# A change to a kernel

A Trainium2 kernel in Tile. Each change is traced through the code before it is run; then its result is given, and at the end why.

## The inputs

From the reference program:

~~~python
kernel_name = 'mk_macaron_d1_jaxref_r8_473f1d'
~~~

The reference program's inputs, by name, type and shape:

~~~text
L0_attn_x: float32 [8, 512, 128]
L0_attn_Wq: float32 [128, 1024]
L0_attn_Wk: float32 [128, 1024]
L0_attn_Wv: float32 [128, 1024]
L0_attn_Wb: float32 [128, 8]
L0_attn_Wa: float32 [128, 8]
L0_attn_Wo: float32 [1024, 128]
L0_attn_ln1_w: float32 [128]
L0_attn_ln1_b: float32 [128]
L0_attn_ln2_w: float32 [128]
L0_attn_ln2_b: float32 [128]
L0_attn_W1: float32 [128, 512]
L0_attn_b1: float32 [512]
L0_attn_W2: float32 [512, 128]
L0_attn_b2: float32 [128]
L0_ffn_w1_w: float32 [512, 128]
L0_ffn_w1_s: float32 [512]
L0_ffn_w2_w: float32 [512, 128]
L0_ffn_w2_s: float32 [512]
L0_ffn_h1_w: float32 [512, 512]
L0_ffn_h1_s: float32 [512]
L0_ffn_h2_w: float32 [512, 512]
L0_ffn_h2_s: float32 [512]
L0_ffn_w3_w: float32 [128, 512]
L0_ffn_w3_s: float32 [128]
~~~

## The kernel

This version passes the check below. Parts that the changes do not touch are left out, as marked.

~~~python
from contextlib import ExitStack
import concourse.bass as bass
import concourse.tile as tile
from concourse import mybir
from concourse.masks import make_identity
from concourse._compat import with_exitstack
F32 = mybir.dt.float32
F16 = mybir.dt.float16
I32 = mybir.dt.int32
AF = mybir.ActivationFunctionType
ALU = mybir.AluOpType
PSUM = bass.MemoryType.PSUM
DRAM = bass.MemoryType.DRAM
P = 128
NB, T, D = 8, 512, 128
V_S1, V_S2, V_H1, V_H2, V_L1W, V_L1B, V_L2W, V_L2B, V_B1 = 0, 4, 8, 12, 16, 17, 18, 19, 20
NVEC = 24
# ... lines 18 to 27 stand in the diff
class Ctx:
    pass
def bc4(ap):
    return ap.unsqueeze(2).to_broadcast([P, 4, P])
def flat(t):
    return t.rearrange("p a b -> p (a b)")
class Kern:
    def __init__(self, nc, tc, ctx, A, C, fast):
        self.nc, self.tc, self.A, self.C, self.fast = nc, tc, A, C, fast
        self.BF = BF_FAST if fast else BF_GEN
        ent = ctx.enter_context
        sfx = "f" if fast else "g"
        self.wp = wp = ent(tc.tile_pool(name="wp" + sfx, bufs=1))
        self.small = ent(tc.tile_pool(name="sm" + sfx, bufs=self.BF["small"]))
        self.pp = ent(tc.tile_pool(name="pp" + sfx, bufs=1, space=PSUM))
        self.dp = ent(tc.tile_pool(name="dp" + sfx, bufs=1, space=DRAM))
        self.x1d = [self.dp.tile([T, D], F32, tag=f"x1d{b}", name=f"x1d{b}") for b in range(NB)]
        self.zd = [self.dp.tile([T, D], F32, tag=f"zd{b}", name=f"zd{b}") for b in range(NB)]
        self.z2d = [self.dp.tile([T, D], F32, tag=f"z2d{b}", name=f"z2d{b}") for b in range(NB)]
        with tc.tile_pool(name="st" + sfx, bufs=2) as stage:
            self.load_weights(wp, stage)
        self.pk = ent(tc.tile_pool(name="pk" + sfx, bufs=1))
        dball = wp.tile([P, 2 * NDB, 4, P], F16, tag="dball", name="dball")
# ... lines 51 to 56 stand in the diff
        return self.pk.tile(shape or [P, 4, P], F16, tag=tag, name=name or tag, bufs=self.BF[tag])
    def ps(self, kind, name, shape=None):
        return self.pp.tile(shape or [P, 4, P], F32, tag="p" + kind, name=name, bufs=PSB[kind])
    def split16(self, src, hi, lo, scale, ehi, elo):
        nc = self.nc
        if ehi is nc.scalar:
            nc.scalar.activation(hi, src, AF.Copy, scale=scale)
        else:
            ehi.tensor_scalar(hi, src, scale, 0.0, ALU.mult, ALU.add)
        if scale == 1.0:
            elo.tensor_tensor(lo, src, hi, ALU.subtract)
        else:
            nc.vector.scalar_tensor_tensor(lo, src, scale, hi, ALU.mult, ALU.subtract)
    def load_weights(self, wp, stage):
        nc, A, C = self.nc, self.A, self.C
        def stg(ap, n):
            st = stage.tile([P, 2048], F32, tag="stage", name="stage")
# ... lines 74 to 78 left out
        self.F = {}
        for i, (n, ap, w) in enumerate((("w1", A["w1"], 512), ("w2", A["w2"], 512), ("h1", kpo("h1"), 2048),
                                        ("h2", kpo("h2"), 2048), ("w3", kpo("w3"), 512))):
            t = wp.tile([P, w], dt, tag="F" + n, name="F" + n)
# ... lines 83 to 91 left out
        def pair(n, ap, w):
            hi = wp.tile([P, w], F16, tag=n + "h", name=n + "h")
# ... lines 94 to 96 left out
        self.Wk = pair("Wk", A["Wk"], 1024)
        self.Wq = pair("Wq", A["Wq"], 1024)
        self.Wv = pair("Wv", A["Wv"], 1024)
        self.A1 = pair("W1", A["W1"], 512)
        self.A2 = tuple(t.rearrange("p (k o) -> p k o", k=4) for t in pair("W2", kpo("W2"), 512))
# ... lines 102 to 111 left out
        hs = HS if self.fast else 1.0
        self.sc = wp.tile([P, 12], F32, tag="sc", name="sc")
        vec = C.vec
        nc.vector.tensor_scalar(self.sc[:, 0:4], vec[:, V_S2 : V_S2 + 4], hs, None, ALU.mult)
        nc.vector.tensor_scalar(self.sc[:, 4:12], vec[:, V_H1 : V_H1 + 8], 1.0 / hs, None, ALU.mult)
        self.w3b = wp.tile([P, P], F32, tag="w3b", name="w3b")
# ... lines 118 to 121 left out
    def mm(self, ps, terms):
        seq = []
        for (wh, wl), (xh, xl) in terms:
            seq.append((wh, xh))
            if xl is not None:
                seq.append((wh, xl))
            if wl is not None:
                seq.append((wl, xh))
        for i, (w, x) in enumerate(seq):
            self.nc.tensor.matmul(ps, w, x, start=(i == 0), stop=(i == len(seq) - 1))
    def rsqrt(self, out, var, n, eps, tag, pool_eng):
        nc, small = self.nc, self.small
        h = small.tile([P, n], F32, tag=tag + "h", name="rs_h")
# ... lines 135 to 142 stand in the diff
                nc.gpsimd.tensor_tensor(u, y, y, ALU.mult)
                nc.gpsimd.tensor_tensor(u, u, h, ALU.mult)
                nc.gpsimd.tensor_scalar(u, u, -1.0, 1.5, ALU.mult, ALU.add)
# ... lines 146 to 244 stand in the diff
        yield
    def f_ln(self, f):
        f.z = self.t32("a", "fz")
        yield from self.layernorm(f.x, f.z)
    def f1_ln(self, f):
        f.x = self.t32("fx", "x")
        f.dst = self.x1d[f.b]
        self.nc.sync.dma_start(f.x, self.tok(self.A["x"][f.b]))
        yield
        yield from self.f_ln(f)
    def f2_ln(self, f):
        nc, b = self.nc, f.b
        f.dst = self.A["out"][b]
        z2 = self.t32("a", "z2f")
        nc.sync.dma_start(z2, self.tok(self.z2d[b]))
        x1 = f.x = self.t32("fx", "x1f")
        nc.sync.dma_start(x1, self.tok(self.x1d[b]))
        yield
        f.n = self.t32("a", "n2")
        yield from self.layernorm(z2, f.n)
        nc.gpsimd.tensor_tensor(x1, x1, z2, ALU.add)
# ... lines 266 to 308 stand in the diff
        nc, C, vec = self.nc, self.C, self.C.vec
        p = self.to_T(S.n32, "B")
        yield
        nT = self.t32("a", "nT", [P, 512])
# ... lines 313 to 356 stand in the diff
        for i, (n, w) in enumerate(seq):
# ... lines 358 to 407 stand in the diff
            if h % 2 == 1:
# ... lines 409 to 419 stand in the diff
        )
# ... lines 421 to 432 stand in the diff
        nc.vector.tensor_tensor_scan(flat(gam), flat(azB), flat(gam), 0.0, ALU.mult, ALU.add)
        yield
        pG = self.ps(kind, "pG")
        yield from self.prod_T(pG, G.kT, G.kT)
# ... lines 437 to 463 stand in the diff
                    yield
                nc.gpsimd.tensor_tensor(G.qg, t32, G.gB, ALU.mult)
            else:
# ... lines 467 to 518 stand in the diff
        g0 = c * 8 + hg * 4
        for i in range(4):
            bs = slice(32 * i, 32 * i + 32)
            nc.sync.dma_start(Db[bs, :, bs], S.dd[g0 : g0 + 4, i, :, :].rearrange("h s t -> s h t"))
            nc.sync.dma_start(Dt[bs, :, bs], S.ddt[g0 : g0 + 4, i, :, :].rearrange("h s t -> s h t"))
# ... lines 524 to 533 stand in the diff
            pz = self.ps("T", "pz")
# ... lines 535 to 547 stand in the diff
            yield
    def stage_V(self, S, c):
        nc = self.nc
        for hg in range(2):
            ps = self.proj(S, c, hg, self.Wv)
# ... lines 553 to 571 stand in the diff
        nc.scalar.copy(R16, v)
        yield
        py = self.ps(f"L{hg}", "py")
        for h in range(4):
            nc.tensor.matmul(py[:, h, :], G.Z[:, h, :], R16[:, h, :], start=True, stop=True)
        yield
        Y0 = self.t16("Y0")
        nc.scalar.copy(Y0, py)
        yield
        pe = self.ps(f"L{hg}", "pe")
        for h in range(4):
            nc.tensor.matmul(pe[:, h, :], G.Lh[:, h, :], Y0[:, h, :], start=True, stop=False)
            nc.tensor.matmul(pe[:, h, :], G.Ll[:, h, :], Y0[:, h, :], start=False, stop=True)
        yield
        r16 = self.t16("r16")
        nc.vector.tensor_tensor(r16, v, pe, ALU.subtract)
# ... lines 588 to 633 stand in the diff
def run_all(*gens):
# ... lines 635 to 759 stand in the diff
    C = Ctx()
# ... lines 761 to 766 stand in the diff
        program(Kern(nc, tc, c2, A, C, True))
def layout(inp):
    import numpy as np
    g = lambda n: np.asarray(inp["L0_attn_" + n])
    f = lambda n: np.asarray(inp["L0_ffn_" + n])
    cols = lambda a: a.reshape(-1, P).T
    vec = np.concatenate(
        [cols(f("w1_s")), cols(f("w2_s")), cols(f("h1_s")), cols(f("h2_s")),
         cols(g("ln1_w")), cols(g("ln1_b")), cols(g("ln2_w")), cols(g("ln2_b")), cols(g("b1"))], axis=1)
    rows = np.stack([f("w3_s"), g("b2")])
    a = {"x": g("x"), "Wq": g("Wq"), "Wk": g("Wk"), "Wv": g("Wv"), "Wb": g("Wb"), "Wa": g("Wa"), "Wo": g("Wo"),
# ... lines 778 to 780 left out
def kernel(**inputs):
# ... lines 782 to 785 left out
    arrays, A = {}, {}
    for k, v in layout(inputs).items():
        arrays["in_" + k] = v
        A[k] = nc.dram_tensor("in_" + k, v.shape, mybir.dt.from_np(v.dtype), kind="ExternalInput").ap()
    A["out"] = nc.dram_tensor("out_0", (NB, T, D), F32, kind="ExternalOutput").ap()
# ... lines 791 to 794 left out
~~~

## The check

Each version is built for the chip and then run in the instruction-level simulator with its race detector on. The run must end, and the outputs must be finite and agree with the reference within bounds. A version can fail by a data race, a semaphore race, a deadlock, NaN or inf, wrong values, a read of memory that it has not written, or a refusal by the build. The simulator fills memory that was never written with NaN and refuses most reads of bytes that still belong to an earlier tile. Tile gives a tile its slot at its first write; tiles of one tag take their slots in the order in which the code first writes them, while other ready work may be reordered; a deadlock over slots is found when the kernel is built. The race detector takes semaphore waits and drains, with what follows from them, as order. Queue order serves between TensorE's matmuls and transposes, except in the row-tile case below; on another engine it does not order a compute instruction's write after an earlier compute instruction's read, whatever the distance. It also counts as data races, when nothing orders them, two engines on one PSUM bank and 32-partition quadrant, reads included; two matmuls from different row tiles of one tiling mode into one bank and quadrant; and two Pool instructions in which different Q7 cores both read or both write the same 16 partitions, the cores being counted from each operand's start partition. A wait on an engine's compute instruction covers its earlier compute instructions. Most reads of SBUF or PSUM bytes last written under another tensor's name are refused, padding included.

## Change 1, to the kernel above

~~~diff
--- before.py
+++ after.py
@@ -18,10 +18,10 @@
 WS = 256.0
 HS = 16.0
 NDB = 2
-KN = dict(qsq="act", ksq="act", rs="dve", qg="pool", gp="fp16", fhi="pool")
+KN = dict(qsq="act", ksq="act", rs="dve", qg="pool", gp="fp16", fhi="pool", flo="dve", npe=False, ype=False)
 BF_FAST = dict(n=2, bp=2, qk=6, a=3, bcB=2, gam=2, kT=1, L=2, kTh=3, kTl=3, v=2, N=1, Zt=2, Za=2, R16=2, Y0=2, r16=1,
-               YI=2, S=3, zs=1, PT=8, Lh=8, Ll=8, Kt=6, kg=6, qg=6, gc=6, Z=4,
-               fx=2, ft=3, fh=8, fl=8, small=2, dr=3)
+               LT=1, Dm=2, DT=1, Dtmp=1, Y=2, S=3, zs=1, PT=8, Lh=8, Ll=8, Kt=6, kg=6, qg=6, gc=6, Z=4,
+               fx=2, ft=2, fh=8, fl=8, small=2, dr=3)
 BF_GEN = dict(BF_FAST)
 PSB = dict(F=3, L0=1, L1=1, B=2, T=1)
 TCARGS = {"schedule_with_timeline_sim": True}
@@ -51,6 +51,15 @@
         nc.gpsimd.memset(dball, 0.0)
         self.dbs = [(dball[:, 2 * i], dball[:, 2 * i + 1]) for i in range(NDB)]
         self.cnt = 0
+        self.group, self.before = None, []
+    def act(self, out, src, func, **kw):
+        ins = self.nc.scalar.activation(out, src, func, **kw).ins
+        if func != self.group:
+            self.group, self.before, self.now = func, getattr(self, "now", []), []
+        self.now.append(ins)
+        for i in self.before:
+            self.tc.add_manual_dep(ins, i.name, mybir.DependencyInfo(mybir.DependencyClass.NoSync, mybir.DependencyReason.DATA),
+                                   reason="one table at a time")
     def t32(self, tag, name=None, shape=None):
         return self.pk.tile(shape or [P, 4, P], F32, tag=tag, name=name or tag, bufs=self.BF[tag])
     def t16(self, tag, name=None, shape=None):
@@ -135,8 +144,10 @@
         u = small.tile([P, n], F32, tag=tag + "u", name="rs_u")
         y = small.tile([P, n], F32, tag=tag + "y", name="rs_y")
         nc.vector.tensor_scalar(h, var, 0.5, 0.5 * eps, ALU.mult, ALU.add)
+        yield
         magic = float(0x5F3759DF - (1 << 22))
         nc.vector.tensor_scalar(y.bitcast(I32), h.bitcast(I32), -0.5, magic, ALU.mult, ALU.add)
+        yield
         for it in range(3):
             o = out if it == 2 else y
             if pool_eng:
@@ -146,99 +157,124 @@
                 nc.gpsimd.tensor_tensor(o, u, y, ALU.mult)
             else:
                 nc.vector.tensor_tensor(u, y, y, ALU.mult)
+                yield
                 nc.vector.scalar_tensor_tensor(u, u, -1.0, h, ALU.mult, ALU.mult)
+                yield
                 nc.vector.scalar_tensor_tensor(o, u, 1.5, y, ALU.add, ALU.mult)
+            yield
     def layernorm(self, src, dst):
         nc, small = self.nc, self.small
         st = small.tile([P, 4, 6], F32, tag="ln_st", name="ln_st")
         mv = small.tile([P, 4, 2], F32, tag="ln_mv", name="ln_mv")
         for c in range(4):
             nc.vector.bn_stats(st[:, c, :], src[:, c, :])
+        yield
         for c in range(4):
             nc.vector.bn_aggr(mv[:, c, :], st[:, c, :])
+        yield
         rs = small.tile([P, 4], F32, tag="ln_rs", name="ln_rs")
-        self.rsqrt(rs, mv[:, :, 1], 4, 1e-5, "ln", False)
-        yield
+        yield from self.rsqrt(rs, mv[:, :, 1], 4, 1e-5, "ln", False)
         for c in range(4):
             nc.gpsimd.tensor_scalar(dst[:, c, :], src[:, c, :], mv[:, c, 0:1], rs[:, c : c + 1], ALU.subtract, ALU.mult)
         yield
     def tok(self, d):
         return d.rearrange("(c p) d -> p c d", p=P)
-    def hidden(self, src, scale):
-        nc = self.nc
-        if not self.fast:
-            return (src,)
-        hi = self.t16("fh", shape=[P, 512])
-        lo = self.t16("fl", shape=[P, 512])
-        e = {"pool": nc.gpsimd, "dve": nc.vector, "act": nc.scalar}[KN["fhi"]]
-        self.split16(src, hi, lo, scale, e, nc.vector)
-        return hi, lo
-    def hid32(self):
-        return self.t32("ft" if self.fast else "fh", "hf", [P, 512])
     def to_T(self, z, kind):
         p = self.ps(kind, "zT")
         for c in range(4):
             self.nc.tensor.transpose(p[:, c, :], z[:, c, :], self.C.ident)
         return flat(p)
+    def split(self, f, dst, n, scale):
+        nc = self.nc
+        for _ in range(n):
+            src = f.act.pop(0)
+            if not self.fast:
+                dst.append((src,))
+                yield
+                continue
+            hi, lo = self.t16("fh", shape=[P, 512]), self.t16("fl", shape=[P, 512])
+            if KN["fhi"] == "act":
+                nc.scalar.activation(hi, src, AF.Copy, scale=scale)
+            else:
+                nc.gpsimd.tensor_scalar(hi, src, scale, 0.0, ALU.mult, ALU.add)
+            dst.append((hi, lo))
+            yield
+            if KN["flo"] == "pool" and scale == 1.0:
+                nc.gpsimd.tensor_tensor(lo, src, hi, ALU.subtract)
+            elif scale == 1.0:
+                nc.vector.tensor_tensor(lo, src, hi, ALU.subtract)
+            else:
+                nc.vector.scalar_tensor_tensor(lo, src, scale, hi, ALU.mult, ALU.subtract)
+            yield
     def f_T(self, f):
-        nc = self.nc
-        p = self.to_T(f.z, "F")
-        yield
+        f.ps.append(self.to_T(f.z, "F"))
+        yield
+    def f_T_act(self, f):
+        p = f.ps.pop(0)
         if self.fast:
-            zh = self.t16("fh", "fzh", [P, 512])
-            zl = self.t16("fl", "fzl", [P, 512])
-            nc.scalar.copy(zh, p)
-            nc.vector.tensor_tensor(zl, p, zh, ALU.subtract)
+            zh, zl = self.t16("fh", "fzh", [P, 512]), self.t16("fl", "fzl", [P, 512])
             f.zT = (zh, zl)
+            self.nc.scalar.copy(zh, p)
+            yield
+            self.nc.vector.tensor_tensor(zl, p, zh, ALU.subtract)
         else:
             z32 = self.hid32()
-            nc.scalar.copy(z32, p)
             f.zT = (z32,)
-        yield
+            self.nc.scalar.copy(z32, p)
+        yield
+    def hid32(self):
+        return self.t32("ft" if self.fast else "fh", "hf", [P, 512])
     def f_gate(self, f):
-        nc, F, vec = self.nc, self.F, self.C.vec
-        f.hs = []
         for j in range(4):
             fs = slice(j * P, (j + 1) * P)
             pa, pb = flat(self.ps("F", "pa")), flat(self.ps("F", "pb"))
-            for w, pp in ((F["w1"], pa), (F["w2"], pb)):
+            f.ps.append((pa, pb))
+            for w, pp in ((self.F["w1"], pa), (self.F["w2"], pb)):
                 for i, x in enumerate(f.zT):
-                    nc.tensor.matmul(pp, w[:, fs], x, start=(i == 0), stop=(i == len(f.zT) - 1))
-            yield
+                    self.nc.tensor.matmul(pp, w[:, fs], x, start=(i == 0), stop=(i == len(f.zT) - 1))
+            yield
+    def f_gate_act(self, f):
+        nc = self.nc
+        for j in range(4):
+            pa, pb = f.ps.pop(0)
             si = self.t32("ft", "si", [P, 512])
-            nc.scalar.activation(si, pa, AF.Silu, scale=vec[:, V_S1 + j : V_S1 + j + 1])
+            self.act(si, pa, AF.Silu, scale=self.C.vec[:, V_S1 + j : V_S1 + j + 1])
+            yield
             hf = self.hid32()
+            f.act.append(hf)
             nc.vector.scalar_tensor_tensor(hf, pb, self.sc[:, j : j + 1], si, ALU.mult, ALU.mult)
             yield
-            f.hs.append(self.hidden(hf, 1.0))
-            yield
-    def f_h(self, f):
-        nc, F = self.nc, self.F
-        hs = f.hs
-        for w, o in ((F["h1"], 4), (F["h2"], 8)):
-            nh = []
-            for j in range(4):
-                pa = flat(self.ps("F", "pa"))
-                for k in range(4):
-                    for i, x in enumerate(hs[k]):
-                        nc.tensor.matmul(pa, w[:, k, j * P : (j + 1) * P], x, start=(k == 0 and i == 0),
-                                         stop=(k == 3 and i == len(hs[k]) - 1))
+    def f_h(self, f, l):
+        w, hs = self.F[("h1", "h2")[l]], f.lay[l]
+        for j in range(4):
+            pa = flat(self.ps("F", "pa"))
+            f.ps.append(pa)
+            for k in range(4):
+                for i, x in enumerate(hs[k]):
+                    self.nc.tensor.matmul(pa, w[:, k, j * P : (j + 1) * P], x, start=(k == 0 and i == 0),
+                                          stop=(k == 3 and i == len(hs[k]) - 1))
                 yield
-                hf = self.hid32()
-                nc.scalar.activation(hf, pa, AF.Gelu, scale=self.sc[:, o + j : o + j + 1])
-                yield
-                nh.append(self.hidden(hf, HS))
-                yield
-            hs = nh
+    def f_h_act(self, f, l):
+        for j in range(4):
+            hf = self.hid32()
+            f.act.append(hf)
+            o = 4 + 4 * l + j
+            self.act(hf, f.ps.pop(0), AF.Gelu, scale=self.sc[:, o : o + 1])
+            yield
+    def f_o(self, f):
+        hs = f.lay[2]
         po = self.ps("F", "po")
+        f.ps.append(po)
         for c in range(4):
             for k in range(4):
                 for i, x in enumerate(hs[k]):
-                    nc.tensor.matmul(po[:, c, :], x[:, c * P : (c + 1) * P], F["w3"][:, k, :], start=(k == 0 and i == 0),
-                                     stop=(k == 3 and i == len(hs[k]) - 1))
-            yield
+                    self.nc.tensor.matmul(po[:, c, :], x[:, c * P : (c + 1) * P], self.F["w3"][:, k, :],
+                                          start=(k == 0 and i == 0), stop=(k == 3 and i == len(hs[k]) - 1))
+            yield
+    def f_o_act(self, f):
+        nc = self.nc
         tmp = self.t32("ft", "fo")
-        nc.vector.tensor_tensor(tmp, po, self.w3b.unsqueeze(1).to_broadcast([P, 4, P]), ALU.mult)
+        nc.vector.tensor_tensor(tmp, f.ps.pop(0), self.w3b.unsqueeze(1).to_broadcast([P, 4, P]), ALU.mult)
         yield
         nc.gpsimd.tensor_tensor(f.x, f.x, tmp, ALU.add)
         nc.sync.dma_start(self.tok(f.dst), f.x)
@@ -266,43 +302,51 @@
         nc.gpsimd.tensor_tensor(x1, x1, self.b2b.unsqueeze(1).to_broadcast([P, 4, P]), ALU.add)
         yield
     def f2_w(self, f):
-        nc, vec = self.nc, self.C.vec
-        p = self.to_T(f.n, "F")
-        yield
-        nT = self.t32("ft", "nT", [P, 512])
-        nc.scalar.activation(nT, p, AF.Identity, bias=vec[:, V_L2B : V_L2B + 1], scale=vec[:, V_L2W : V_L2W + 1])
-        nh = self.t16("n16", "n2h", [P, 512]) if not self.fast else self.t16("fh", "n2h", [P, 512])
-        nl = self.t16("n16", "n2l", [P, 512]) if not self.fast else self.t16("fl", "n2l", [P, 512])
-        self.split16(nT, nh, nl, 1.0, nc.vector, nc.vector)
-        yield
-        hs = []
+        f.ps.append(self.to_T(f.n, "F"))
+        yield
         for j in range(4):
             pa = flat(self.ps("F", "pa"))
-            self.mm(pa, [(sl(self.A1, ALL, slice(j * P, (j + 1) * P)), (nh, nl))])
-            yield
+            f.ps.append(pa)
+            self.mm(pa, [(sl(self.A1, ALL, slice(j * P, (j + 1) * P)), f.n16)])
+            yield
+        po = self.ps("F", "po")
+        f.ps.append(po)
+        for c in range(4):
+            self.mm(po[:, c, :], [(sl(f.w[k], ALL, slice(c * P, (c + 1) * P)), sl(self.A2, ALL, k, ALL)) for k in range(4)])
+            yield
+    def f2_w_act(self, f):
+        nc, vec = self.nc, self.C.vec
+        nT = self.t32("ft", "nT", [P, 512])
+        nc.scalar.activation(nT, f.ps.pop(0), AF.Identity, bias=vec[:, V_L2B : V_L2B + 1], scale=vec[:, V_L2W : V_L2W + 1])
+        f.act.append(nT)
+        yield
+        for j in range(4):
             hf = self.t32("ft", "hf", [P, 512])
-            nc.scalar.activation(hf, pa, AF.Gelu, bias=vec[:, V_B1 + j : V_B1 + j + 1], scale=1.0 / WS)
-            yield
-            hi = self.t16("n16" if not self.fast else "fh", "a1h", [P, 512])
-            lo = self.t16("n16" if not self.fast else "fl", "a1l", [P, 512])
-            e = {"pool": nc.gpsimd, "dve": nc.vector, "act": nc.scalar}[KN["fhi"]]
-            self.split16(hf, hi, lo, HS, e, nc.vector)
-            hs.append((hi, lo))
-            yield
-        po = self.ps("F", "po")
-        for c in range(4):
-            self.mm(po[:, c, :], [(sl(hs[k], ALL, slice(c * P, (c + 1) * P)), sl(self.A2, ALL, k, ALL)) for k in range(4)])
-            yield
-        nc.vector.scalar_tensor_tensor(f.x, po, 1.0 / (WS * HS), f.x, ALU.mult, ALU.add)
-        yield
+            f.act.append(hf)
+            self.act(hf, f.ps.pop(0), AF.Gelu, bias=vec[:, V_B1 + j : V_B1 + j + 1], scale=1.0 / WS)
+            yield
+        nc.vector.scalar_tensor_tensor(f.x, f.ps.pop(0), 1.0 / (WS * HS), f.x, ALU.mult, ALU.add)
+        yield
+    def f2_w_split(self, f):
+        nc = self.nc
+        nT = f.act.pop(0)
+        nh, nl = self.t16("fh", "n2h", [P, 512]), self.t16("fl", "n2l", [P, 512])
+        f.n16 = (nh, nl)
+        nc.gpsimd.tensor_scalar(nh, nT, 1.0, 0.0, ALU.mult, ALU.add)
+        yield
+        nc.vector.tensor_tensor(nl, nT, nh, ALU.subtract)
+        yield
+        yield from self.split(f, f.w, 4, HS)
     def stage_A1(self, S):
         nc = self.nc
         b = S.b
         x1 = self.t32("a", "x1")
         nc.sync.dma_start(x1, self.tok(self.x1d[b]))
+        yield
         z = self.t32("a", "z")
         yield from self.layernorm(x1, z)
         nc.sync.dma_start(self.tok(self.zd[b]), z)
+        yield
         S.n32 = self.t32("a", "n")
         yield from self.layernorm(z, S.n32)
     def stage_A2(self, S):
@@ -313,44 +357,44 @@
         nc.scalar.activation(nT, p, AF.Identity, bias=vec[:, V_L1B : V_L1B + 1], scale=vec[:, V_L1W : V_L1W + 1])
         nhl = self.t16("n", "nhl", [P, 2, 512])
         nh, nl = nhl[:, 0], nhl[:, 1]
+        S.n = (nh, nl)
+        yield
         self.split16(nT, nh, nl, 1.0, nc.gpsimd, nc.gpsimd)
-        S.n = (nh, nl)
         yield
         pl = self.ps("B", "pl", [40, 512])
         self.mm(pl, [(self.Wg, S.n)])
         yield
         sg = self.t32("a", "sg", [40, 4, P])
         nc.scalar.activation(flat(sg), pl, AF.Tanh, scale=0.5 / WS)
+        yield
         nc.vector.tensor_scalar(sg, sg, 0.5, 0.5, ALU.mult, ALU.add)
         yield
         az = self.t32("a", "az", [40, 4, P])
         g = self.t32("a", "g", [40, 4, P])
         R = slice(32, 40)
-        nc.gpsimd.memset(g[R], 0.0)
+        nc.vector.memset(g[R], 0.0)
         nc.vector.tensor_copy(az[R], sg[R])
         nc.vector.tensor_copy(g[R, :, 0:1], sg[R, :, 0:1])
-        nc.gpsimd.memset(az[R, :, 0:1], 0.0)
-        yield
+        nc.vector.memset(az[R, :, 0:1], 0.0)
         nc.vector.tensor_tensor_scan(flat(g[R]), flat(az[R]), flat(g[R]), 0.0, ALU.mult, ALU.add)
         dt = lambda n, sh, dt: self.dp.tile(sh, dt, tag=n, name=n, bufs=self.BF["dr"])
         S.azd = dt("azd", [4, 8, P], F32)
         S.gd = dt("gd", [4, 8, P], F32)
         nc.sync.dma_start(S.azd.rearrange("c h t -> h c t"), az[R])
         nc.sync.dma_start(S.gd.rearrange("c h t -> h c t"), g[R])
+        yield
         pbt = self.ps("B", "pbt", [P, 4, 8])
         for c in range(4):
             nc.tensor.transpose(pbt[:, c, :], sg[0:8, c, :], C.ident[0:8, 0:8])
         yield
         S.bp = self.t32("bp", shape=[P, 4, 8])
         nc.vector.tensor_copy(S.bp, pbt)
-        S.ld = dt("ld", [32, 4, 32, 32], F32)
+        S.ld = dt("ld", [32, 4, 32, 32], F16)
         S.dd = dt("dd", [32, 4, 32, 32], F16)
         S.ddt = dt("ddt", [32, 4, 32, 32], F16)
-        S.G, S.raw, S.St = {}, {}, {}
-        S.b2 = S.inv = False
         yield
     def proj(self, S, c, hg, W):
-        ps = flat(self.ps("B", "pproj"))
+        ps = flat(self.ps("F", "pproj"))
         ts = slice(c * P, (c + 1) * P)
         hs = slice(hg * 512, (hg + 1) * 512)
         seq = [(S.n[0], W[0]), (S.n[0], W[1]), (S.n[1], W[0])]
@@ -358,50 +402,53 @@
             self.nc.tensor.matmul(ps, n[:, ts], w[:, hs], start=(i == 0), stop=(i == 2))
         return ps
     def stage_B1(self, S, c, hg):
+        raw = S.raw[c, hg] = []
+        for W in (self.Wk, self.Wq):
+            ps = self.proj(S, c, hg, W)
+            yield
+            s = self.t32("qk")
+            raw.append(s)
+            self.act(flat(s), ps, AF.Silu, scale=1.0 / WS)
+            yield
+    def stage_B1n(self, S, c):
         nc, small = self.nc, self.small
-        ss = small.tile([P, 2, 4], F32, tag="ss", name="ss")
-        rn = small.tile([P, 2, 4], F32, tag="rn", name="rn")
-        raw = []
-        for j, W in ((0, self.Wk), (1, self.Wq)):
-            ps = self.proj(S, c, hg, W)
-            yield
-            s = self.t32("qk")
-            nc.scalar.activation(flat(s), ps, AF.Silu, scale=1.0 / WS)
-            yield
+        raw = S.raw[c, 0] + S.raw[c, 1]
+        ss = small.tile([P, 4, 4], F32, tag="ss", name="ss")
+        rn = small.tile([P, 4, 4], F32, tag="rn", name="rn")
+        for j in range(4):
             for h in range(4):
                 junk = small.tile([P, P], F16, tag="junk", name="junk", bufs=1)
                 acc = ss[:, j, h : h + 1]
-                if KN["ksq" if j == 0 else "qsq"] == "act":
-                    nc.scalar.activation(junk, s[:, h, :], AF.Square, accum_out=acc)
+                s = raw[j][:, h, :]
+                if KN["ksq" if j % 2 == 0 else "qsq"] == "act":
+                    nc.scalar.activation(junk, s, AF.Square, accum_out=acc)
                 else:
-                    nc.vector.tensor_tensor_reduce(junk, s[:, h, :], s[:, h, :], 1.0, 0.0, ALU.mult, ALU.add, acc)
+                    nc.vector.tensor_tensor_reduce(junk, s, s, 1.0, 0.0, ALU.mult, ALU.add, acc)
                 if h % 2 == 1:
                     yield
-            raw.append(s)
-        self.rsqrt(flat(rn), flat(ss), 8, 1e-6, "l2", KN["rs"] == "pool")
-        yield
-        for j in range(2):
+        yield from self.rsqrt(flat(rn), flat(ss), 16, 1e-6, "l2", KN["rs"] == "pool")
+        for j in range(4):
             nc.gpsimd.tensor_tensor(raw[j], raw[j], bc4(rn[:, j, :]), ALU.mult)
             yield
-        S.raw[c, hg] = raw
     def heads_T(self, src, kind):
         ps = self.ps(kind, "pkT")
         for h in range(4):
             self.nc.tensor.transpose(ps[:, h, :], src[:, h, :], self.C.ident)
         return ps
-    def pair_T(self, ps):
+    def pair_T(self, ps, G, name):
         nc = self.nc
         if KN["gp"] == "fp16":
             th, tl = self.t16("kTh"), self.t16("kTl")
+            setattr(G, name, (th, tl))
             nc.scalar.copy(th, ps)
             yield
             nc.vector.tensor_tensor(tl, ps, th, ALU.subtract)
             yield
-            return th, tl
-        t32 = self.t32("kT")
-        nc.scalar.copy(t32, ps)
-        yield
-        return t32, None
+        else:
+            t32 = self.t32("kT")
+            setattr(G, name, (t32, None))
+            nc.scalar.copy(t32, ps)
+            yield
     def prod_T(self, ps, x, y):
         for h in range(4):
             self.mm(ps[:, h, :], [(sl(x, ALL, h, ALL), sl(y, ALL, h, ALL))])
@@ -409,11 +456,12 @@
                 yield
     def stage_B2k(self, S, c, hg, kind="B"):
         nc = self.nc
-        G = S.G[c, hg] = Ctx()
+        G = S.G[c, hg]
         h0 = hg * 4
         kn = S.raw[c, hg][0]
         azB = self.t32("bcB", "azB")
         nc.sync.dma_start(azB, S.azd[c : c + 1, h0 : h0 + 4, :].to_broadcast([P, 4, P]))
+        yield
         G.gam = gam = self.t32("gam")
         nc.gpsimd.affine_select(
             gam, bc4(S.bp[:, c, h0 : h0 + 4]), [[0, 4], [-1, P]], ALU.is_equal, 0.0, base=0, channel_multiplier=1
@@ -421,12 +469,14 @@
         yield
         ps = self.heads_T(kn, kind)
         yield
-        G.kT = yield from self.pair_T(ps)
+        yield from self.pair_T(ps, G, "kT")
         if c > 0:
             G.gB = self.t32("bcB", "gB")
             nc.sync.dma_start(G.gB, S.gd[c : c + 1, h0 : h0 + 4, :].to_broadcast([P, 4, P]))
+            yield
             G.kg = self.t32("kg")
             nc.vector.tensor_tensor(G.kg, ps, G.gB, ALU.mult)
+            yield
             G.gc = self.t32("gc", shape=[P, 4])
             nc.gpsimd.tensor_copy(G.gc, G.gB[:, :, 127])
             yield
@@ -437,27 +487,28 @@
         G.L = L = self.t32("L")
         nc.vector.tensor_tensor(L, pG, gam, ALU.mult)
         yield
+        nc.gpsimd.affine_select(L, L, [[0, 4], [-1, P]], ALU.not_equal, 1.0, base=0, channel_multiplier=1)
+        yield
+        G.Lh = self.t16("Lh")
+        nc.scalar.copy(G.Lh, L)
+        yield
         for i in range(4):
             bs = slice(32 * i, 32 * i + 32)
             nc.sync.dma_start(
-                S.ld[c * 8 + h0 : c * 8 + h0 + 4, i, :, :].rearrange("h s t -> s h t"), L[bs, :, bs]
+                S.ld[c * 8 + h0 : c * 8 + h0 + 4, i, :, :].rearrange("h s t -> s h t"), G.Lh[bs, :, bs]
             )
-        nc.gpsimd.affine_select(L, L, [[0, 4], [-1, P]], ALU.not_equal, 1.0, base=0, channel_multiplier=1)
-        yield
-        if c == 3 and hg == 1:
-            S.b2 = True
+        yield
     def stage_B2q(self, S, c, hg, kind="B"):
         nc = self.nc
         G = S.G[c, hg]
-        gam, L = G.gam, G.L
         kn, qn = S.raw[c, hg]
         ps = self.heads_T(qn, kind)
         yield
-        qT = yield from self.pair_T(ps)
+        yield from self.pair_T(ps, G, "qT")
         if c > 0:
             G.qg = self.t32("qg")
             if KN["qg"] == "pool":
-                t32 = qT[0]
+                t32 = G.qT[0]
                 if KN["gp"] == "fp16":
                     t32 = self.t32("kT")
                     nc.scalar.copy(t32, ps)
@@ -467,52 +518,50 @@
                 nc.vector.tensor_tensor(G.qg, ps, G.gB, ALU.mult)
             yield
         pP = self.ps(kind, "pP")
-        yield from self.prod_T(pP, G.kT, qT)
+        yield from self.prod_T(pP, G.kT, G.qT)
         if c < 3:
             G.Kt = self.t32("Kt")
-            nc.gpsimd.tensor_tensor(G.Kt, kn, gam[:, :, 127:128].to_broadcast([P, 4, P]), ALU.mult)
+            nc.gpsimd.tensor_tensor(G.Kt, kn, G.gam[:, :, 127:128].to_broadcast([P, 4, P]), ALU.mult)
             yield
         G.PT = self.t32("PT")
-        nc.vector.tensor_tensor(G.PT, pP, gam, ALU.mult)
-        yield
-        G.Lh = self.t16("Lh")
-        nc.scalar.copy(G.Lh, L)
+        nc.vector.tensor_tensor(G.PT, pP, G.gam, ALU.mult)
         yield
         G.Ll = self.t16("Ll")
-        nc.gpsimd.tensor_tensor(G.Ll, L, G.Lh, ALU.subtract)
-        yield
-    def stage_I(self, S):
-        nc = self.nc
-        assert S.b2
-        LT = self.t32("YI", "LT", [P, 32, 32])
-        nc.sync.dma_start(LT, S.ld.rearrange("g i s t -> (g i) s t"))
-        Dm = self.t32("YI", "Dm", [P, 32, 32])
+        nc.gpsimd.tensor_tensor(G.Ll, G.L, G.Lh, ALU.subtract)
+        yield
+    def stage_I(self, S, p):
+        nc = self.nc
+        us = slice(16 * p, 16 * p + 16)
+        LT = self.t16("LT", shape=[P, 32, 32])
+        for h in range(2):
+            nc.sync.dma_start(LT[64 * h : 64 * h + 64], S.ld[us].rearrange("g i s t -> (g i) s t"))
+        yield
+        Dm = self.t16("Dm", shape=[P, 32, 16])
         nc.gpsimd.memset(Dm, 0.0)
-        nc.gpsimd.memset(flat(Dm)[:, 0:1024:33], 1.0)
+        for h in range(2):
+            nc.gpsimd.memset(flat(Dm)[64 * h : 64 * h + 64, 256 * h : 256 * h + 256 : 17], 1.0)
         yield
         for s in range(31):
-            m, j = 31 - s, s + 1
-            tmp = self.pk.tile([P, 256], F32, tag="Dtmp", name="Dtmp", bufs=1)
-            tv = tmp[:, 0 : m * j].rearrange("p (a b) -> p a b", b=j)
+            m, j = 31 - s, min(s + 1, 16)
+            tv = self.t16("Dtmp", shape=[P, 256])[:, 0 : m * j].rearrange("p (a b) -> p a b", b=j)
             nc.vector.tensor_tensor(
                 tv,
                 LT[:, s, s + 1 : 32].unsqueeze(2).to_broadcast([P, m, j]),
                 Dm[:, s : s + 1, 0:j].to_broadcast([P, m, j]),
                 ALU.mult,
             )
+            yield
             nc.vector.tensor_tensor(Dm[:, s + 1 : 32, 0:j], Dm[:, s + 1 : 32, 0:j], tv, ALU.subtract)
             yield
-        D2 = self.t16("YI", "D2", [P, 2, 32, 32])
-        D16, DT16 = D2[:, 0], D2[:, 1]
-        nc.vector.tensor_copy(D16, Dm)
-        nc.sync.dma_start(S.dd.rearrange("g i s t -> (g i) s t"), D16)
-        nc.vector.tensor_copy(DT16, Dm.rearrange("p a b -> p b a"))
-        nc.sync.dma_start(S.ddt.rearrange("g i s t -> (g i) s t"), DT16)
-        S.inv = True
+        DT = self.t16("DT", shape=[P, 16, 32])
+        nc.vector.tensor_copy(DT, Dm.rearrange("p s t -> p t s"))
+        for h in range(2):
+            ps, ts = slice(64 * h, 64 * h + 64), slice(16 * h, 16 * h + 16)
+            nc.sync.dma_start(S.dd[us].rearrange("g i s t -> (g i) s t")[:, :, ts], Dm[ps])
+            nc.sync.dma_start(S.ddt[us].rearrange("g i t s -> (g i) t s")[:, ts, :], DT[ps])
         yield
     def stage_T(self, S, c, hg):
         nc, C = self.nc, self.C
-        assert S.inv
         G = S.G[c, hg]
         Db, Dt = self.dbs[self.cnt % NDB]
         self.cnt += 1
@@ -524,10 +573,15 @@
         yield
         pm = self.ps("T", "pm")
         for h in range(4):
-            nc.tensor.matmul(pm[:, h, :], G.Lh[:, h, :], Db[:, h, :], start=True, stop=True)
+            nc.tensor.matmul(pm[:, h, :], G.Lh[:, h, :], Db[:, h, :], start=True, stop=not KN["npe"])
+            if KN["npe"]:
+                nc.tensor.matmul(pm[:, h, :], C.id16, C.nid16, start=False, stop=True)
         yield
         N = self.t16("N")
-        nc.vector.tensor_tensor(N, pm, C.ident.unsqueeze(1).to_broadcast([P, 4, P]), ALU.subtract)
+        if KN["npe"]:
+            nc.scalar.copy(N, pm)
+        else:
+            nc.vector.tensor_tensor(N, pm, C.ident.unsqueeze(1).to_broadcast([P, 4, P]), ALU.subtract)
         yield
         acc = U = Dt
         for it in range(3):
@@ -535,13 +589,14 @@
             for h in range(4):
                 nc.tensor.matmul(pz[:, h, :], N[:, h, :], U[:, h, :], start=True, stop=True)
             yield
+            if it > 0:
+                an = self.t16("Za")
+                nc.vector.tensor_tensor(an, acc, U, ALU.subtract if it == 1 else ALU.add)
+                acc = an
+                yield
             if it < 2:
                 U = self.t16("Zt")
                 nc.scalar.copy(U, pz)
-                yield
-                an = self.t16("Za")
-                nc.vector.tensor_tensor(an, acc, U, ALU.subtract if it == 0 else ALU.add)
-                acc = an
             else:
                 G.Z = self.t16("Z")
                 nc.vector.tensor_tensor(G.Z, acc, pz, ALU.subtract)
@@ -553,19 +608,20 @@
             yield
             v = self.t32("v")
             S.G[c, hg].v = v
-            nc.scalar.activation(flat(v), ps, AF.Silu, scale=1.0 / WS)
+            self.act(flat(v), ps, AF.Silu, scale=1.0 / WS)
             yield
     def stage_L(self, S, c, hg):
-        nc = self.nc
+        nc, C = self.nc, self.C
         G = S.G[c, hg]
         h0 = hg * 4
         S0 = S.St.get(hg)
-        v = G.v
         if c > 0:
             pr = self.ps(f"L{hg}", "pr")
             for h in range(4):
                 nc.tensor.matmul(pr[:, h, :], G.kg[:, h, :], S0[:, h, :], start=True, stop=True)
             yield
+        v = G.v
+        if c > 0:
             nc.vector.tensor_tensor(v, v, pr, ALU.subtract)
             yield
         R16 = self.t16("R16")
@@ -588,46 +644,56 @@
         yield
         pc = self.ps(f"L{hg}", "pc")
         for h in range(4):
-            nc.tensor.matmul(pc[:, h, :], G.Z[:, h, :], r16[:, h, :], start=True, stop=True)
-        yield
-        YO = self.t32("YI", "YO", [P, 8, P])
-        Y, o = YO[:, 0:4], YO[:, 4:8]
-        nc.vector.tensor_tensor(Y, pc, Y0, ALU.add)
+            nc.tensor.matmul(pc[:, h, :], G.Z[:, h, :], r16[:, h, :], start=True, stop=not KN["ype"])
+            if KN["ype"]:
+                nc.tensor.matmul(pc[:, h, :], C.id16, Y0[:, h, :], start=False, stop=True)
+        yield
+        G.Y, G.S0 = self.t32("Y"), S0
+        if KN["ype"]:
+            nc.scalar.copy(G.Y, pc)
+        else:
+            nc.vector.tensor_tensor(G.Y, pc, Y0, ALU.add)
         yield
         if c < 3:
             pS = self.ps(f"L{hg}", "pS")
             for h in range(4):
-                nc.tensor.matmul(pS[:, h, :], G.Kt[:, h, :], Y[:, h, :], start=True, stop=True)
+                nc.tensor.matmul(pS[:, h, :], G.Kt[:, h, :], G.Y[:, h, :], start=True, stop=True)
             yield
             Sn = self.t32("S")
+            S.St[hg] = Sn
             if c == 0:
                 nc.scalar.copy(Sn, pS)
             else:
                 nc.gpsimd.tensor_tensor(Sn, S0, bc4(G.gc), ALU.mult)
+                yield
                 nc.vector.tensor_tensor(Sn, pS, Sn, ALU.add)
-            S.St[hg] = Sn
-            yield
+            yield
+    def stage_O(self, S, c, hg):
+        nc = self.nc
+        G = S.G[c, hg]
+        h0 = hg * 4
         po = self.ps(f"L{hg}", "poT")
         for h in range(4):
             if c > 0:
-                nc.tensor.matmul(po[:, h, :], S0[:, h, :], G.qg[:, h, :], start=True, stop=False)
-            nc.tensor.matmul(po[:, h, :], Y[:, h, :], G.PT[:, h, :], start=(c == 0), stop=True)
-            if h % 2 == 1:
-                yield
+                nc.tensor.matmul(po[:, h, :], G.S0[:, h, :], G.qg[:, h, :], start=True, stop=False)
+            nc.tensor.matmul(po[:, h, :], G.Y[:, h, :], G.PT[:, h, :], start=(c == 0), stop=True)
+            yield
+        o = G.Y
         nc.scalar.copy(o, po)
         yield
         pw = self.ps(f"L{hg}", "pw", [P, P])
         for h in range(4):
             nc.tensor.matmul(pw, o[:, h, :], self.Wo[:, h0 + h, :], start=(h == 0), stop=(h == 3))
-        yield
+            if h % 2 == 1:
+                yield
         cs = slice(c * P, (c + 1) * P)
         if hg == 0:
-            S.z2 = self.t32("zs", "z2", [P, P])
-            nc.sync.dma_start(S.z2, self.zd[S.b][cs, :])
-        nc.vector.tensor_tensor(S.z2, pw, S.z2, ALU.add)
-        yield
+            S.z2[c] = self.t32("zs", "z2", [P, P])
+            nc.sync.dma_start(S.z2[c], self.zd[S.b][cs, :])
+        nc.vector.tensor_tensor(S.z2[c], pw, S.z2[c], ALU.add)
         if hg == 1:
-            nc.sync.dma_start(self.z2d[S.b][cs, :], S.z2)
+            nc.sync.dma_start(self.z2d[S.b][cs, :], S.z2[c])
+        yield
 def sl(pair, *idx):
     return tuple(None if p is None else p[idx] for p in pair)
 ALL = slice(None)
@@ -635,125 +701,107 @@
     for g in gens:
         for _ in g:
             pass
-class Mixer:
-    def __init__(self):
-        self.len = {"I": 33, "A": 12, "B1": 21, "V": 4, "T": 22}
-    def mix(self, streams):
-        live = [[k, g, a, b, 0, self.len.get(k, 40)] for k, g, a, b in streams]
-        while live:
-            x = min(live, key=lambda x: x[2] + (x[3] - x[2]) * x[4] / x[5])
-            try:
-                next(x[1])
-                x[4] += 1
-            except StopIteration:
-                self.len[x[0]] = max(x[4], 1)
-                live.remove(x)
-def weave(a, b, n):
-    for _ in a:
-        yield
-        for _ in range(n):
-            if next(b, b) is not b:
-                yield
-    yield from b
 def chain(*gens):
     for g in gens:
         yield from g
-W = dict(YB7=(0.0, 0.4), XB2=(0.0, 0.15), XI=(0.0, 0.5), XT=(0.75, 1.0), XV=(0.6, 0.9), XF=(0.0, 1.0),
-         YL0=(0.0, 0.75), YL1=(0.2, 0.95), YT=(0.2, 0.9), YV=(0.4, 0.8), YB1=(0.0, 0.9), YB2=(0.0, 0.6), YF=(0.3, 1.1),
-         YA1=(0.0, 1.0), YA2=(0.3, 0.8), YB3=(0.45, 1.0), YF1=(0.2, 0.8))
-FX = 0.8
-UB1 = ((0, 1), (2, 3), (4, 5, 6), (7,))
-class Part:
-    def __init__(self, gen, n):
-        self.gen, self.n, self.done = gen, n, 0
-    def upto(self, frac):
-        while self.done < frac * self.n:
-            try:
-                next(self.gen)
-            except StopIteration:
-                return
-            self.done += 1
-            yield
 def program(k):
-    mx = Mixer()
-    St = {}
+    St = []
     for b in range(NB):
-        St[b] = Ctx()
-        St[b].b = b
-        St[b].f1, St[b].f2 = Ctx(), Ctx()
-        St[b].f1.b = St[b].f2.b = b
-    b1 = lambda S, us: chain(*(k.stage_B1(S, u // 2, u % 2) for u in us))
-    b2k = lambda S, c, kind: chain(k.stage_B2k(S, c, 0, kind), k.stage_B2k(S, c, 1, kind))
-    b2q = lambda S, c, kind: chain(k.stage_B2q(S, c, 0, kind), k.stage_B2q(S, c, 1, kind))
-    b2u = lambda S, c, hg: chain(k.stage_B2k(S, c, hg), k.stage_B2q(S, c, hg))
-    b2 = lambda S, c: chain(b2u(S, c, 0), b2u(S, c, 1))
-    f1a = lambda b: chain(k.f1_ln(St[b].f1), k.f_T(St[b].f1))
-    f1b = lambda b: chain(k.f_gate(St[b].f1), k.f_h(St[b].f1))
-    def ffn(b1, b2):
-        f1 = St[b1].f1 if b1 < NB else None
-        f2 = St[b2].f2 if b2 >= 0 else None
-        if f1 and f2:
-            yield from weave(k.f_gate(f1), k.f2_ln(f2), 3)
-            yield from k.f2_w(f2)
-            yield from weave(k.f_h(f1), k.f_ln(f2), 2)
-        elif f1:
-            yield from chain(k.f_gate(f1), k.f_h(f1))
-        elif f2:
-            yield from chain(k.f2_ln(f2), k.f2_w(f2), k.f_ln(f2))
-        if f2:
-            yield from chain(k.f_T(f2), k.f_gate(f2), k.f_h(f2))
-    run_all(f1a(0), f1b(0), k.stage_A1(St[0]), k.stage_A2(St[0]), b1(St[0], (0, 1)))
-    f1 = Part(chain(f1a(1), f1b(1), k.stage_A1(St[1])) if NB > 1 else iter(()), 56)
-    for c in range(3):
-        mx.mix([
-            (("B2", c), b2(St[0], c), 0, 1),
-            ("B1", b1(St[0], (2 * c + 2, 2 * c + 3)), 0.15, 1.15),
-            (("Fp", c), f1.upto((c + 1) / 3 if c < 2 else 9), 0.1, 1.1),
-        ])
-    if NB > 2:
-        run_all(f1a(2))
-    run_all(b2k(St[0], 3, "T"))
-    pend = b2q(St[0], 3, "T")
-    for b in range(NB):
-        S = St[b]
-        N = St.get(b + 1)
-        F = Part(ffn(b + 2, b - 1), 48 * (b + 2 < NB) + 74 * (b > 0))
-        x = [
-            ("I", k.stage_I(S), *W["XI"]),
-            ("V", k.stage_V(S, 0), *W["XV"]),
-            ("T", chain(k.stage_T(S, 0, 0), k.stage_T(S, 0, 1)), *W["XT"]),
-            (("FX", b + 2 < NB, b == 0), F.upto(FX), *W["XF"]),
-        ]
-        x.append(("B2x", pend, *W["XB2"]))
-        if b == 0 and N:
-            x.append(("A2", k.stage_A2(N), *W["YA2"]))
-        mx.mix(x)
+        S = Ctx()
+        S.b = b
+        S.f1, S.f2 = Ctx(), Ctx()
+        for f in (S.f1, S.f2):
+            f.b, f.ps, f.act, f.w, f.lay = b, [], [], [], ([], [], [])
+        S.G = {(c, hg): Ctx() for c in range(4) for hg in range(2)}
+        S.raw, S.St, S.z2 = {}, {}, {}
+        St.append(S)
+    def both(stage, S, c):
+        for hg in range(2):
+            run_all(stage(S, c, hg))
+    def gate(f):
+        run_all(k.f_T(f), k.f_T_act(f))
+        pipe(k.f_gate(f), 1, k.f_gate_act(f), 2, k.split(f, f.lay[0], 4, 1.0))
+    def hid(f, l):
+        pipe(k.f_h(f, l), 4, k.f_h_act(f, l), 1, k.split(f, f.lay[l + 1], 4, HS))
+    def last(f):
+        run_all(k.f_o(f), k.f_o_act(f))
+    def f2w(f):
+        pe, ac, sp = k.f2_w(f), k.f2_w_act(f), k.f2_w_split(f)
+        for g, n in ((pe, 1), (ac, 1), (sp, 2)):
+            take(g, n)
+        for _ in range(4):
+            for g, n in ((pe, 1), (ac, 1), (sp, 2)):
+                take(g, n)
+        run_all(pe, ac, sp)
+    def first(f):
+        run_all(k.f1_ln(f))
+        gate(f)
+        hid(f, 0)
+        hid(f, 1)
+        last(f)
+    def at(b):
+        return St[b] if 0 <= b < NB else None
+    def step(b, c):
+        S, S1, S2, S3, R = at(b), at(b + 1), at(b + 2), at(b + 3), at(b - 1)
+        if S:
+            run_all(k.stage_V(S, c))
+        if S1:
+            both(k.stage_B1, S1, c)
+        f = {0: S2 and S2.f1, 2: R and R.f2}.get(c)
+        if f:
+            gate(f)
+        if S1:
+            run_all(k.stage_B1n(S1, c))
+        Sq, cq = (S1, c - 1) if c else (S, 3)
+        if Sq:
+            for hg in range(2):
+                run_all(k.stage_B2k(Sq, cq, hg), k.stage_B2q(Sq, cq, hg))
+            if cq % 2:
+                run_all(k.stage_I(Sq, cq // 2))
+        if S:
+            run_all(k.stage_L(S, c, 0), k.stage_L(S, c, 1), k.stage_O(S, c, 0), k.stage_O(S, c, 1))
+        St_, ct = (S, c + 1) if c < 3 else (S1, 0)
+        if St_:
+            both(k.stage_T, St_, ct)
+        if c == 0:
+            if R:
+                run_all(k.f2_ln(R.f2))
+            if S2:
+                hid(S2.f1, 0)
+        if c == 1:
+            if S2:
+                hid(S2.f1, 1)
+                last(S2.f1)
+            if R:
+                f2w(R.f2)
+                run_all(k.f_ln(R.f2))
+        if c == 2:
+            if R:
+                hid(R.f2, 0)
+            if S2:
+                run_all(k.stage_A1(S2), k.stage_A2(S2))
+        if c == 3:
+            if R:
+                hid(R.f2, 1)
+                last(R.f2)
+            if S3:
+                run_all(k.f1_ln(S3.f1))
+    first(St[0].f1)
+    run_all(k.stage_A1(St[0]), k.stage_A2(St[0]))
+    if NB > 1:
+        run_all(k.f1_ln(St[1].f1))
+    for b in range(-1, NB + 1):
         for c in range(4):
-            y = [
-                (("L0", c), k.stage_L(S, c, 0), *W["YL0"]),
-                (("L1", c), k.stage_L(S, c, 1), *W["YL1"]),
-            ]
-            if c < 3:
-                y.append(("T", chain(k.stage_T(S, c + 1, 0), k.stage_T(S, c + 1, 1)), *W["YT"]))
-                y.append(("V", k.stage_V(S, c + 1), *W["YV"]))
-            if N:
-                y.append((("B1", c), b1(N, UB1[c]), *W["YB1" if c < 3 else "YB7"]))
-                if c > 0:
-                    y.append((("B2", c - 1), b2(N, c - 1), *W["YB2"]))
-                if c == 3:
-                    y.append(("B3", b2k(N, 3, "T"), *W["YB3"]))
-                    pend = b2q(N, 3, "T")
-            if b + 2 < NB:
-                if c == 2:
-                    y.append(("A1", k.stage_A1(St[b + 2]), *W["YA1"]))
-                if c == 3:
-                    y.append(("A2", k.stage_A2(St[b + 2]), *W["YA2"]))
-            if b + 3 < NB and c == 3:
-                y.append(("F1", f1a(b + 3), *W["YF1"]))
-            y.append((("FY", b + 2 < NB, b == 0, c), F.upto(FX + (1 - FX) * (c + 1) / 2 if c < 1 else 9), *W["YF"]))
-            mx.mix(y)
-    f = St[NB - 1].f2
-    run_all(k.f2_ln(f), k.f2_w(f), k.f_ln(f), k.f_T(f), k.f_gate(f), k.f_h(f))
+            step(b, c)
+def take(g, n):
+    for _ in range(n):
+        next(g, None)
+def pipe(a, n, b, m, c):
+    for _ in range(4):
+        take(a, n)
+        take(b, m)
+        take(c, 2)
+    run_all(a, b, c)
 @with_exitstack
 def macaron_kernel(ctx: ExitStack, tc: tile.TileContext, A):
     nc = tc.nc
@@ -761,6 +809,12 @@
     const = ctx.enter_context(tc.tile_pool(name="const", bufs=1))
     C.ident = const.tile([P, P], F32, tag="ident", name="ident")
     make_identity(nc, C.ident)
+    if KN["npe"] or KN["ype"]:
+        C.id16 = const.tile([P, P], F16, tag="id16", name="id16")
+        nc.vector.tensor_copy(C.id16, C.ident)
+    if KN["npe"]:
+        C.nid16 = const.tile([P, P], F16, tag="nid16", name="nid16")
+        nc.vector.tensor_scalar(C.nid16, C.ident, -1.0, None, ALU.mult)
     C.vec = const.tile([P, NVEC], F32, tag="vec", name="vec")
     nc.sync.dma_start(C.vec, A["vec"])
     with ExitStack() as c2:
~~~

### Trace

1. Hunks, in order.
   - `KN` gains `flo`, `npe`, `ype`. `YI` gives way to `LT`, `Dm`, `DT`, `Dtmp`, `Y`, and `ft` goes 3 to 2.
   - `act` adds NoSync edges between activation groups.
   - `rsqrt` becomes a generator.
   - The FFN is split into PE, act and split generators over tags `ft`, `fh`, `fl` and PSUM `F`.
   - A1/A2: two memsets move to VectorE, `ld` becomes F16, and `proj` moves to PSUM `F`.
   - B1 is split from B1n (16 norms); B2k sends `G.Lh` blocks to `ld`.
   - `stage_I(S, p)` inverts half of the blocks, with two column halves on 128 partitions.
   - T reorders `Za`. L is split from O, with tags `Y` and `S`.
   - `program` becomes a static schedule; `C.id16` and `C.nid16` stay unbuilt.

2. Space. Old: `YI` 2 x 4096, `Dtmp` 1024, one `ft` 2048, total 11264 B. New: `LT` 2048, `Dm` 2 x 1024, `DT` 1024, `Dtmp` 512, `Y` 2 x 2048, total 9728 B. The `small` tiles grow by a few hundred bytes. The sum falls.

3. `rsqrt` without `yield from` would run nothing. The two printed callers, `layernorm` and `stage_B1n`, both use `yield from`. In `ss`, each `[j, h]` of 4 x 4 is written by an accumulation before `flat(ss)` is read.

4. `stage_I` indices. For p=1, `us` is 16..31, which is chunks 2 and 3 in `c * 8 + h0`. 16 x 4 gives 64 partitions, loaded twice into `LT`. Half 0 diagonal: (s, s) is flat 17s, 0..255. Half 1 holds column t-16, and row 16+t' is 256+17t', matching `256 * h : 256 * h + 256 : 17`. Trips: s=0 gives m=31, j=1; s=15 gives 16 x 16 = 256; s=30 gives 1 x 16. For s<16 half 1's row s is zero, so the short j loses nothing. From s=16 all 16 columns are used. `Dtmp` [P,256] holds the largest trip.

5. Outputs: `Dm[ps]` is [64,32,16] into `dd[:, :, ts]`, and `DT[ps]` is [64,16,32] into `ddt[:, ts, :]`. The halves cover all bytes. `ld` is F16 on both sides, so no HWDGE cast arises. The diagonal 1 now inside `ld` is never read, since `LT[:, s, s+1:32]` starts past it.

6. Pool: the full memset of `Dm` starts at partition 0 and the diagonal memset of half 1 at partition 64, so different Q7 cores write partitions 64..127. Does anything order them? The Trainium skill's GPSIMD page says consecutive Pool instructions are no barrier between cores. Both accesses name one tile, and Tile tracks write-after-write and emits the semaphores. No critical section hides them. This leans on Tile's wait, a residual risk.

7. `stage_T` algebra. it0: U1=N·D. it1: pz=N·U1, an=D-U1, U2=pz. it2: pz=N·U2, an=D-U1+U2, Z=an-pz. This is the same series as before. `Za` and `Zt` hold two each; PSUM `T` is freed by each copy. Is a fp16 recursion in `Dm` too coarse? `N` measures Lh·D-I, so the series corrects D's error, and `pe`/`r16` corrects again. The effect should be small.

8. Pipe of the gate. Per trip: `pa,pb`, then `si` and `hf`, then `hi` and `lo`. `F`=3: the second trip's `pb` takes the first `pa`'s slot, freed by `si`. `ft`=2: `si2` takes `si1`'s slot, `hf2` takes `hf1`'s after its split. `hid`: four yields per j match `take(a, 4)`; `fh` holds 4+4=8. `f2w`: the first takes give zT, nT, nh and nl, so `f.n16` exists at the first `mm`; after four trips `f.w` has 4 entries before `po`.

9. Order of stages. I(p=0) of S1 runs at c=2 and T(S1,0) at c=3. I(p=1) of S runs at c=0 and T(S,2) at c=1. B2(S,3) precedes L(S,0). `last(S2.f1)` at c=1 precedes A1 at c=2. O(S,3) precedes `f2_ln` one step later. `z2d` chunks are all written.

10. Slot counts. `PT`, `Lh`, `Ll`: (4-c)+c chunks = 8. `Kt`: 3 chunks = 6. `kg`, `qg`, `gc`: 3 chunks = 6. `Z` 4, `v` 2, `dr` 3 fit. `fx`: x of S2.f1 and of R.f2, two. `a`: z of S3.f1 is held to the gate with no `a` write between; sg, az, g make three.

11. `qk`=6: B1(c) writes four while raw[c-1] holds four, and B2(c-1) stands later in the code. Deadlock? B2 of hg 0 needs `bcB`, `gam`, `kTh`, `L`, `kT` and PSUM `B`, none first written by B1, the gate or B1n in between. Its scalar work uses `nc.scalar.copy`, outside `act`'s edges. It is ready work, may go ahead, and frees two tiles, enough for hg 1.

12. `n`=2: A2(S2) at c=2 writes a third `nhl` while V(S,3) still must read S.n. V's matmuls need `F` slots; A2 takes none (`pl` is on `B`), and `act` puts V's Silu only after the earlier Gelus of `hid(R.f2, 0)`. V can overtake, so the release comes.

13. `S`=3: in L(c,1) the new `Sn` is the fourth, needing S0 of hg 0, which O(c,0) reads. O(c,0) uses PSUM `L0`, `G.Y`, `qg`, `PT`, all available, independent of L(c,1). It can run first. `zs`=1 is released by the hg 1 DMA.

14. `act` edges run from a new instruction to older ones, all on ScalarE. Steps 11 to 13 need only later work without a backward act edge, so no cycle forms. In `stage_O`, `o = G.Y` is overwritten after the `po` matmuls that read it, through a tracked tile. The VectorE memsets of `g[R]` and `az[R]` start at partition 32 and precede the scan.

15. Weighing. No certain fault was met. The riskiest new places are the three oversubscribed tags, closed by independent consumers such as `proj` on `F`, and the `Dm` diagonal memset across Q7 cores, closed by Tile's tracking of the tile. The likely result is a pass; a slot deadlock is the next candidate.

Verdict before the run: it passes the check (chance of passing: 73 in 100).

### Result

The version passed the check.

## Why change 1 passed

A near version deadlocked:

~~~text
DeadlockException: Deadlock detected!
Tile Dm_2585 (needed by I-2586, InstMemset from kernel.py::540) is waiting for a slot of tag 'Dm' (without tag= or offset=, a tile's tag is its name) of pool 'pkf' (bufs=1); all of that tag's slots are held by Dm_1704.
Tile x_2233 (needed by I-2234, InstDMACopy from kernel.py::288) is waiting for a slot of tag 'fx' of pool 'pkf' (bufs=2); all of that tag's slots are held by x_532, x_887.
Tile z2_3257 (needed by I-3258, InstDMACopy from kernel.py::695) is waiting for a slot of tag 'zs' of pool 'pkf' (bufs=1); all of that tag's slots are held by z2_2768.
[cut]
~~~

From that version to this one (the hunks that bear on the fault; 9 others are left out):

~~~diff
--- before.py
+++ after.py
@@ -21,5 +21,5 @@
 KN = dict(qsq="act", ksq="act", rs="dve", qg="pool", gp="fp16", fhi="pool", flo="dve", npe=False, ype=False)
 BF_FAST = dict(n=2, bp=2, qk=6, a=3, bcB=2, gam=2, kT=1, L=2, kTh=3, kTl=3, v=2, N=1, Zt=2, Za=2, R16=2, Y0=2, r16=1,
-               LT=1, Dm=1, Dtmp=1, Y=2, S=3, zs=1, PT=8, Lh=8, Ll=8, Kt=6, kg=6, qg=6, gc=6, Z=4,
+               LT=1, Dm=2, DT=1, Dtmp=1, Y=2, S=3, zs=1, PT=8, Lh=8, Ll=8, Kt=6, kg=6, qg=6, gc=6, Z=4,
                fx=2, ft=2, fh=8, fl=8, small=2, dr=3)
 BF_GEN = dict(BF_FAST)
@@ -790,9 +787,8 @@
             if S3:
                 run_all(k.f1_ln(S3.f1))
-    for b in range(min(2, NB)):
-        first(St[b].f1)
-        run_all(k.stage_A1(St[b]), k.stage_A2(St[b]))
-    if NB > 2:
-        run_all(k.f1_ln(St[2].f1))
+    first(St[0].f1)
+    run_all(k.stage_A1(St[0]), k.stage_A2(St[0]))
+    if NB > 1:
+        run_all(k.f1_ln(St[1].f1))
     for b in range(-1, NB + 1):
         for c in range(4):
~~~

The riskiest place is the seam between prologue and loop. `for b in range(-1, NB + 1)` starts with `S2 = at(1)` and `S3 = at(2)`, so the loop itself runs `gate`, both `hid`, `last`, A1 and A2 of `St[1]`, then `f1_ln` of `St[2]`. The passing prologue leaves exactly that: `first(St[0].f1)`, A1/A2 of `St[0]`, and `f1_ln(St[1].f1)`.

The near version also ran `for b in range(min(2, NB))` with `first`, A1/A2, and `f1_ln(St[2].f1)`, so that work came twice. The lists `f.lay` were not cleared, so the second `f_h` and `f_o` read `hs[0..3]`, the first run's tiles. Twelve old `fh` tiles must then stay live for 8 slots. The old `lay[0]` is freed only by a second `f_h`, whose `F` tile follows the first run's `po`, which needs `lay[2]`: a cycle.

The message fits. `x_2233` is likely the second load for `St[2]`; `x_532`, likely the x of `St[1]`, waits for its second `last`. The `Dm` and `zs` lines likely follow: their first writes need no stalled input, so they took slots and kept them. `Dm=2` alone would not free `fx`. The cut message does not name `fh`. The deciding rule is Tile's slot rule, as the check states it, plus the code's lists.

The trace in hindsight. Steps 10 to 13 decided the pass: the slot counts and the independent consumers for `qk`, `n` and `S` hold when recounted (eight wanted against 6, three against 2, four against 3). Step 2's 11264 and 9728 bytes also hold.

The gap is in step 9: it orders the steady stages but never checks where the prologue ends and b = -1 begins, nor that each `f.lay` is filled once. Step 8's "4+4=8" depends on that. The result settles the doubts over slots and, in the simulator, over the two `Dm` memsets of step 6; the chip was not run.

To carry over. When a schedule is rewritten as a prologue plus a loop with look-ahead, list what the first loop trips run and check that the prologue has not already run it, above all where stages append to lists whose entries keep tile slots live.
